# A change to a kernel

A Trainium2 kernel in raw Bass. Each change is traced through the code before it is run; then its result is given, and at the end why.

## The inputs

From the reference program:

~~~python
kernel_name = 'mk_conv_preact_d2_conv_nchw256_718ce3'
~~~

The reference program's inputs, by name, type and shape:

~~~text
x: float32 [4, 256, 64, 64]
L0_conv_w_off: float32 [27, 256, 3, 3]
L0_conv_b_off: float32 [27]
L0_conv_w_conv: float32 [256, 256, 3, 3]
L1_conv_w1: float32 [256, 256, 3, 3]
L1_conv_gamma1: float32 [256]
L1_conv_beta1: float32 [256]
L1_conv_w2: float32 [256, 256, 3, 3]
L1_conv_gamma2: float32 [256]
L1_conv_beta2: float32 [256]
~~~

## The kernel

This version passes the check below. Parts that the changes do not touch are left out, as marked.

~~~python
def build(nc, x, w_off, b_off, w_conv, w1, w2, bn_params, ident, group_avg, sel_hl, base, out):
    import concourse.bass as bass
    from concourse import mybir
    from contextlib import ExitStack
    F32, F32R, BF16, I32 = mybir.dt.float32, mybir.dt.float32r, mybir.dt.bfloat16, mybir.dt.int32
    ALU, ACT, AX = mybir.AluOpType, mybir.ActivationFunctionType, mybir.AxisListType
    ds = bass.ds
    NB, C, H, W = 4, 256, 64, 64
    CT = C // 128
    TAPS = 9
    RC = 8
    PX = RC * W
    NR = H // RC
# ... lines 14 to 20 stand in the diff
    tbl = [nc.dram_tensor(f"quads{b}", (QP, QP, 4, C), F32).ap() for b in range(NB)]
    x1_d = nc.dram_tensor("x1", (NB, C, H, W), F32).ap()
    h1_d = nc.dram_tensor("h1", (NB, C, H, W), F32).ap()
    def rows_of(t, b, r0, n):
        v = t.rearrange("b (t c) h w -> b c t h w", c=128)
        return v[ds(b, 1), :, :, ds(r0, n), :].rearrange("b c t h w -> (b c) t (h w)")
    def flat(ap):
        return ap.rearrange("p t h w -> p t (h w)")
    outer = ExitStack()
    names = ExitStack()
    def sem(n):
        return names.enter_context(nc.semaphore(n))
    def need(eng, s, v):
        if not isinstance(v, int) or v > 0:
            eng.wait_ge(s, v)
    s_held = sem("held")
    def hold(eng, s, v):
        if isinstance(v, int) and v <= 0:
            return
        eng.wait_ge(s, v)
        eng.sem_inc(s_held, 1)
    def sb(stack, n, shape, dt=F32):
        return stack.enter_context(nc.sbuf_tensor(n, shape, dt))
# ... lines 44 to 50 stand in the diff
        class Chunk:
            def __init__(self, b, r, r_half, p, first, last):
                self.b, self.r, self.p, self.first, self.last = b, r, p, first, last
                self.n, self.half = b * NR + r, b * (NR // 2) + r_half
# ... lines 55 to 60 stand in the diff
                emit(2 * j + 1, j, 1, False, False)
                emit(2 * j + 2, j + 1, 0, False, False)
            emit(NR - 1, NR // 2 - 1, 1, False, True)
        one = ExitStack()
        with one:
            G = sb(one, "G", [128, RING, 4 * C])
# ... lines 67 to 73 stand in the diff
            pf = sb(one, "pf", [128, 2, 2, CT, 10, W + 2], F32R)
            yT = sb(one, "yT", [128, PT, C])
            om_c = sb(one, "om_c", [64, PX])
            om = sb(one, "om", [128, PT, 27])
# ... lines 78 to 80 left out
            mk = sb(one, "mk", [128, 3, PT * TAPS])
# ... lines 82 to 85 left out
            xres = sb(one, "xres", [128, 2, CT, PX])
            x1c = sb(one, "x1c", [128, CT, PX])
            h1c = sb(one, "h1c", [128, CT, PX])
            idn = sb(one, "idn", [128, 128])
            gavg = sb(one, "gavg", [128, 128])
# ... lines 91 to 103 stand in the diff
            wmm = sb(one, "wmm", [2, 4])
            wall = sb(one, "wall", [128, 8])
            psA = ps(one, "psA", [128, 512])
            psX = ps(one, "psX", [128, 512])
# ... lines 108 to 124 stand in the diff
            s_gnst, s_gnmm, s_gnv, s_gnsq, s_gnok = sem("gn_moments"), sem("gn_group_sums"), sem("gn_var"), sem("gn_sqrt"), sem("gn_ready")
            s_gch, s_gsum = sem("gn_step"), sem("gn_aggregated")
            CREDIT = 2
            o_load = [sem(f"o_x_loaded{i}") for i in range(2)]
            o_y, o_hi, o_split, o_conv = sem("o_y_ready"), sem("o_hi_ready"), sem("o_split_ready"), sem("o_conv_done")
            o_tr, o_yt, o_tw = sem("o_y_transposed"), sem("o_yT_ready"), sem("o_table_written")
            o_omc, o_om, o_sig, o_ix, o_idx = sem("o_om_evacuated"), sem("o_om_turned"), sem("o_om_ready"), sem("o_index_step"), sem("o_index_ready")
            d_pick, d_qpick = sem("d_weights_picked"), sem("d_rows_picked")
            d_g = [sem(f"d_gathered{i}") for i in range(RING)]
            d_m0, d_mac, d_tr, d_st, d_conv = sem("d_first_corner"), sem("d_mac_done"), sem("d_transposed"), sem("d_st_ready"), sem("d_conv_done")
            d_xl = [sem(f"d_xres_loaded{i}") for i in range(2)]
            d_x1, d_stat, d_store = sem("d_x1_ready"), sem("d_stats_done"), sem("d_x1_stored")
# ... lines 137 to 157 stand in the diff
            def _(sp):
                for dst, src in ((idn[:], ident), (gavg[:], group_avg), (selhl[:], sel_hl),
                                 (base_s[:].rearrange("p r i -> p (r i)"), base.rearrange("p r i -> p (r i)")),
                                 (raw_off, w_off.rearrange("(t c) k j -> c t k j", c=128)),
                                 (gb[:], bn_params)):
# ... lines 163 to 218 stand in the diff
                            for dy in range(2):
                                for dx in range(2):
                                    dst = tbl[o.b][ds(o.r * RC + h + 1 - dy, PT, step=2), 1 - dx:1 - dx + W, 2 * dy + dx, :]
                                    sp.dma_start(dst.rearrange("t x c -> x t c"),
                                                 yT[64 * h:64 * h + 64, :, :]).then_inc(o_tw, 16)
# ... lines 224 to 230 left out
            def _(pool):
                pool.memset(ones[:], 1.0).then_inc(s_zero, 1)
                pool.memset(boff[:], 0.0).then_inc(s_zero, 1)
                pool.memset(xf[:], 0.0).then_inc(s_zero, 1)
# ... lines 235 to 244 stand in the diff
                    pool.tensor_copy(quad_c[:, d.p, :], quad[:, ds(d.r, 1), :].rearrange("p r i -> p (r i)")).then_inc(d_qpick, 1)
                    hold(pool, d_qpick, d.n + 1)
                    for i in range(NG):
                        if i % PT == RING % PT:
                            hold(pool, d_tr, TAPS * d.n + (i - RING) // PT + 1 + CREDIT)
                        pool.indirect_dma_start(
                            out=G[:, i % RING, :], out_offset=None, in_=tbl[d.b].rearrange("y x q c -> (y x) (q c)"),
                            in_offset=bass.IndirectOffsetOnAxis(ap=quad_c[:, d.p, i:i + 1], axis=0)).then_inc(d_g[i % RING], 16)
                schedule(pool, emit)
            @block.scalar
# ... lines 255 to 315 stand in the diff
                    act.activation(ST[:, k % 3], psT[:], ACT.Copy).then_inc(d_st, 1)
                for free in (f_h, d_m0):
                    act.sem_inc(free, CREDIT)
                schedule(act, emit)
            @block.vector
            def _(dve):
                count = [0]
                def step(ins):
# ... lines 324 to 329 stand in the diff
                step(dve.tensor_copy(woff[:, :, :, 0:27], raw_off))
# ... lines 331 to 337 stand in the diff
                    step(dve.tensor_reduce(wst[:, 2:3], raw, AX.X, ALU.min))
                    dve.tensor_scalar(wst[:, 2:3], wst[:, 2:3], -1.0, None, ALU.mult).then_inc(s_wtr, 1)
                    dve.wait_ge(s_wrd, 2 * m + 1)
# ... lines 341 to 348 left out
                    step(dve.tensor_scalar(wall[:, 4:5], wall[:, 4:5], 1.0 / 3.0, None, ALU.mult))
                    step(dve.tensor_tensor(wall[:, 5:6], wall[:, 2:3], wall[:, 4:5], ALU.add))
# ... lines 351 to 389 stand in the diff
                    rows = slice(c.top, c.top + c.rows)
                    for t in range(CT):
# ... lines 392 to 402 left out
                def finish_deform(b, r, n, p, half):
                    dve.wait_ge(d_conv, TAPS * (n + 1))
                    dve.wait_ge(d_xl[p], 16 * (half + 1))
                    need(dve, d_store, 16 * n)
                    dve.tensor_tensor(x1c[:], psD[:], xres[:, p], ALU.add).then_inc(d_x1, 1)
                    need(dve, d_x1, n + 1 + CREDIT)
# ... lines 409 to 421 stand in the diff
                        ins.then_inc(o_ix, 1)
                        c0[0] = c0[0] + 1
# ... lines 424 to 442 left out
                    for q in range(4):
                        ins = dve.tensor_tensor(kt(w4[:, q, :]), kt(mk[:, 1 + q // 2, :]), yx((P, Lf)[q % 2], 1), ALU.mult)
                    go(ins)
                    go(dve.scalar_tensor_tensor(kt(mk[:, 1, :]), yx(Fl, 0), float(QP), yx(Fl, 1), ALU.mult, ALU.add))
# ... lines 447 to 453 stand in the diff
                        dve.tensor_copy(wts_c[:, d.p, :], wts[:, ds(d.r, 1), :].rearrange("p r i -> p (r i)")).then_inc(d_pick, 1)
                        dve.wait_ge(d_pick, d.n + 1)
                    for k in range(TAPS):
                        if d:
                            for q in range(1, 4):
                                for t in range(PT):
# ... lines 460 to 514 stand in the diff
                        for t in range(CT):
                            for part in range(2):
                                ins = pe.matmul(acc[:, oc, :].rearrange("p (h w) -> p h w", h=RC), w[:, t, tap, oc * m:(oc + 1) * m],
                                                pad[:, c.p, part, t, dy:dy + RC, dx:dx + W],
                                                start=(first and t == 0 and part == 0), stop=(last and t == CT - 1 and part == 1))
                    return ins
                def deform_tap(d, k):
# ... lines 522 to 524 left out
                    for oc in range(CT):
                        for t in range(CT):
# ... lines 527 to 536 stand in the diff
                            for t in range(PT):
                                for c in range(CT):
                                    ins = pe.transpose(psT[:, c, t * 128:(t + 1) * 128],
                                                       G[:, (PT * k + t) % RING, c * 128:(c + 1) * 128], idn[:])
                            ins.then_inc(d_tr, 1)
                            if k > 0:
                                deform_tap(d, k - 1)
# ... lines 544 to 576 stand in the diff
        two = ExitStack()
        names2 = ExitStack()
        with two, names2:
# ... lines 580 to 586 stand in the diff
            XN = 2 * CT * 10 * W
            xg = flat_work[:, 0:XN].rearrange("p (q t h w) -> p q t h w", q=2, t=CT, h=10)
            bn2_stats = sb(two, "bn2_stats", [128, CT, NCH, 6])
            mv2 = sb(two, "mv2", [128, CT, 2])
            sq = sb(two, "sq", [128, CT])
# ... lines 592 to 598 stand in the diff
            e_lh = [sem2(f"e_h1_loaded{i}") for i in range(4)]
            e_st = [sem2(f"e_out_stored{i}") for i in range(4)]
            e_r1, e_mac, e_r2, e_sum = (sem2(n) for n in ("e_relu1", "e_mixed", "e_relu2", "e_out_ready"))
# ... lines 602 to 608 left out
                def emit(c):
                    hold(sp, g_split, c.n - 1 + CR)
                    sp.dma_start(flat(xg[:, c.p, :, c.top:c.top + c.rows, :]), rows_of(h1_d, c.b, c.y0, c.rows)).then_inc(g_load[c.p], 16)
# ... lines 612 to 626 left out
                def emit(c):
                    hold(pool, g_hi, c.n + 1)
                    rows = slice(c.top, c.top + c.rows)
                    if c.first or c.last:
                        edge = 0 if c.first else 9
                        for t in range(CT):
                            pool.memset(pg[:, c.p, 1, t, edge, 1:W + 1].bitcast(F32), 0.0)
                            pool.memset(pg[:, c.p, 0, t, edge, 1:W + 1].bitcast(F32), 0.0)
                    for t in range(CT):
                        i = pool.tensor_tensor(pg[:, c.p, 1, t, rows, 1:W + 1], xg[:, c.p, t, rows, :],
                                               pg[:, c.p, 0, t, rows, 1:W + 1].bitcast(F32), ALU.subtract)
                    i.then_inc(g_split, 1)
# ... lines 639 to 653 left out
                def emit(c):
                    act.wait_ge(g_load[c.p], 16 * (c.half + 1))
                    act.wait_ge(g_conv, c.n - 1 + CR)
                    rows = slice(c.top, c.top + c.rows)
                    for t in range(CT):
                        act.activation(pg[:, c.p, 0, t, rows, 1:W + 1], xg[:, c.p, t, rows, :], ACT.Relu,
                                       bias=bias_b[:, 0, t:t + 1], scale=scale_b[:, 0, t:t + 1])
                    for t in range(CT):
                        i = act.activation(xg[:, c.p, t, rows, :], xg[:, c.p, t, rows, :], ACT.Relu,
                                           bias=bias_b[:, 0, t:t + 1], scale=scale_b[:, 0, t:t + 1])
                    i.then_inc(g_hi, 1)
# ... lines 665 to 687 left out
            def _(dve):
                def batch_norm(m, stats):
# ... lines 690 to 696 left out
                    dve.wait_ge(g_bch, 4 * m + 2)
                    dve.tensor_tensor(scale_b[:, m, :], sq[:], gb[:, 2 * m, :], ALU.mult).then_inc(g_bch, 1)
                    dve.wait_ge(g_bch, 4 * m + 3)
                    dve.tensor_tensor(bias_b[:, m, :], mv2[:, :, 0], scale_b[:, m, :], ALU.mult).then_inc(g_bch, 1)
# ... lines 701 to 707 stand in the diff
                    dve.tensor_copy(dst, psG[:, c.p]).then_inc(g_h, 1)
                    for t in range(CT):
                        i = dve.bn_stats(bn2_stats[:, t, ds(c.n, 1), :].rearrange("p r s -> p (r s)"), psG[:, c.p, t, :])
                    i.then_inc(g_stat, 1)
# ... lines 712 to 717 left out
                with dve.Fori(0, NCH // 4) as j:
# ... lines 719 to 730 left out
                        mix(u)
                        add_x1(u - 1)
# ... lines 733 to 739 stand in the diff
                    for tap in range(TAPS):
                        dy, dx = tap // 3, tap % 3
# ... lines 742 to 748 stand in the diff
                    i.then_inc(g_conv, 1)
                pe.sem_inc(g_conv, CR)
# ... lines 751 to 770 left out
    ins = {"x": np.asarray(x), "w_off": by_input(L0_conv_w_off), "b_off": np.asarray(L0_conv_b_off),
           "w_conv": by_input(L0_conv_w_conv), "w1": by_input(L1_conv_w1), "w2": by_input(L1_conv_w2),
           "bn_params": params, "ident": eye, "group_avg": group, "sel_hl": sel, "base": grid}
# ... lines 774 to 779 left out
~~~

## The check

Each version is built for the chip and then run in the instruction-level simulator with its race detector on. The run must end, and the outputs must be finite and agree with the reference within bounds. A version can fail by a data race, a semaphore race, a deadlock, NaN or inf, wrong values, a read of memory that it has not written, or a refusal by the build. The simulator fills memory that was never written with NaN and refuses most reads of bytes that still belong to an earlier tile. The race detector takes semaphore waits and drains, with what follows from them, as order. Queue order serves between TensorE's matmuls and transposes, except in the row-tile case below; on another engine it does not order a compute instruction's write after an earlier compute instruction's read, whatever the distance. It also counts as data races, when nothing orders them, two engines on one PSUM bank and 32-partition quadrant, reads included; two matmuls from different row tiles of one tiling mode into one bank and quadrant; and two Pool instructions in which different Q7 cores both read or both write the same 16 partitions, the cores being counted from each operand's start partition. A wait on an engine's compute instruction covers its earlier compute instructions. Most reads of SBUF or PSUM bytes last written under another tensor's name are refused, padding included.

## Change 1, to the kernel above

~~~diff
--- before.py
+++ after.py
@@ -14,7 +14,7 @@
     NCH = NB * NR
     PT = PX // 128
     NG = TAPS * PT
-    RING = 9
+    RING = 12
     QP = 65
     NW = CT * TAPS * C
     EPS = 1e-5
@@ -44,7 +44,7 @@
     def ps(stack, n, shape, dt=F32):
         return stack.enter_context(nc.psum_tensor(n, shape, dt))
     with outer, names:
-        q2b = sb(outer, "q2b", [128, CT, TAPS, C], BF16)
+        qw = sb(outer, "qw", [128, CT, TAPS, C], F32R)
         bn1_stats = sb(outer, "bn1_stats", [128, CT, NCH, 6])
         gb = sb(outer, "gb", [128, 4, CT])
         eps_t = sb(outer, "eps_t", [128, 1])
@@ -55,6 +55,8 @@
                 self.top = 1 if first else 0
                 self.rows = 10 - (1 if first else 0) - (1 if last else 0)
                 self.y0 = r * RC - (0 if first else 1)
+            def before(self):
+                return Chunk(self.b, self.r - 1, self.half - self.b * (NR // 2) - (1 - self.p), 1 - self.p, False, False)
         def walk(eng, emit):
             emit(0, 0, 0, True, False)
             with eng.Fori(0, NR // 2 - 1) as j:
@@ -67,7 +69,6 @@
             ST = sb(one, "ST", [128, 3, CT, PX])
             wconv = sb(one, "wconv", [128, CT, TAPS, C])
             woff = sb(one, "woff", [128, CT, TAPS, 64], F32R)
-            q1 = sb(one, "q1", [128, CT, TAPS, C], F32R)
             xo = sb(one, "xo", [128, 2, CT, 10, W])
             xf = sb(one, "xf", [128, 2, CT, 10, W])
             po = sb(one, "po", [128, 2, 2, CT, 10, W + 2], F32R)
@@ -91,13 +92,14 @@
             selhl = sb(one, "selhl", [64, 27])
             boff = sb(one, "boff", [64, 1])
             ones = sb(one, "ones", [128, 128])
-            st0 = sb(one, "st0", [128, NB, CT, NR, 6])
+            xz = sb(one, "xz", [128, 2, CT, PX])
+            st0 = sb(one, "st0", [128, CT, NR, 6])
             st1 = sb(one, "st1", [128, CT, NR, 6])
-            mv = sb(one, "mv", [128, NB * CT, 2])
-            gm = sb(one, "gm", [128, NB * CT, 2])
-            gsq = sb(one, "gsq", [128, NB * CT])
-            sc0 = sb(one, "sc0", [128, NB, CT])
-            bi0 = sb(one, "bi0", [128, NB, CT])
+            mv = sb(one, "mv", [128, CT, 2])
+            gm = sb(one, "gm", [128, CT, 2])
+            gsq = sb(one, "gsq", [128, CT])
+            sc0 = sb(one, "sc0", [128, CT])
+            bi0 = sb(one, "bi0", [128, CT])
             sc1 = sb(one, "sc1", [128, CT])
             bi1 = sb(one, "bi1", [128, CT])
             wst = sb(one, "wst", [128, 4])
@@ -108,17 +110,18 @@
             psT = ps(one, "psT", [128, CT, PX])
             psD = ps(one, "psD", [128, CT, PX])
             psF = ps(one, "psF", [128, CT, PX])
-            ps_yT, ps_om, ps_gn, ps_w = psX[:, 0:C], psX[:, 256:256 + PT * 27], psX[:, 384:400], psX[:, 404:412]
+            ps_yT, ps_om = psX[:, 0:C], psX[:, 256:256 + PT * 27]
+            ps_gn = psF[:, 0, 0:2 * CT]
+            ps_w_row, ps_w = psD[0:2, 0, 0:128], psD[:, 1, 0:8]
             stage = G[:, 0:5, :].rearrange("p s c -> p (s c)")[:, 0:NW]
-            stage_g = G[:, 5:9, :].rearrange("p s c -> p (s c)")
+            tmpq = G[:, 5:10, :].rearrange("p s c -> p (s c)")[:, 0:NW]
             raw_off = ST[:, 0, :, :].rearrange("p t x -> p (t x)")[:, 0:CT * TAPS * 27].rearrange(
                 "p (t k j) -> p t k j", t=CT, k=TAPS)
-            tmpq = wconv[:, :, :, :].rearrange("p t k o -> p (t k o)")
             zero_sb = xf[:, 0, :, :, :].rearrange("p t h w -> p (t h w)")[:, 0:2 * C]
             s_const, s_zero, s_edge, s_wraw = sem("const_loaded"), sem("zeros_set"), sem("edges_written"), sem("wraw_loaded")
             s_wconv = sem("wconv_loaded")
-            s_sx = [sem(f"stat_x_loaded{i}") for i in range(2)]
-            s_sxd = sem("stat_x_done")
+            z_load = [sem(f"z_x_loaded{i}") for i in range(2)]
+            z_stat = sem("z_stats_done")
             s_init = sem("init_steps")
             s_tern, s_wtr, s_wrd, s_wbc = sem("ternary_done"), sem("w_transposed"), sem("w_reduced"), sem("w_broadcast")
             s_woff = sem("woff_split")
@@ -137,21 +140,14 @@
             f_load = [sem(f"f_x1_loaded{i}") for i in range(2)]
             f_y, f_hi, f_split, f_conv = sem("f_y_ready"), sem("f_hi_ready"), sem("f_split_ready"), sem("f_conv_done")
             f_h, f_stat, f_store = sem("f_h1_ready"), sem("f_stats_done"), sem("f_h1_stored")
-            def schedule(eng, emit, tail=None):
-                def slot(s, do_o, do_d, do_f):
+            def schedule(eng, emit):
+                for s in range(-2, NB + 1):
                     def at(r, rh, p, first, last):
-                        c = lambda b: Chunk(b, r, rh, p, first, last)
-                        emit(s, c(s + 1) if do_o else None, c(s) if do_d else None, c(s - 1) if do_f else None)
+                        emit(s, *(Chunk(b, r, rh, p, first, last) if 0 <= b < NB else None for b in (s + 2, s + 1, s, s - 1)))
                     walk(eng, at)
-                slot(-1, True, False, False)
-                slot(0, True, True, False)
-                for s in range(1, NB - 1):
-                    slot(s, True, True, True)
-                slot(NB - 1, False, True, True)
-                slot(NB, False, False, True)
-            NSX = NB * NR
-            O_TAPS = {2: [0, 1], 3: [2, 3], 4: [4, 5], 5: [6, 7], 6: [8]}
-            F_TAPS = {4: [0, 1], 5: [2, 3], 6: [4, 5], 7: [6, 7], 8: [8]}
+            O_TAPS = {1: [0, 1], 2: [2, 3], 3: [4], 4: [5, 6], 5: [7], 6: [8]}
+            F_TAPS = {2: [0], 3: [1, 2], 4: [3], 5: [4, 5], 6: [6], 7: [7, 8]}
+            NORMS = [(0, 0), (0, 1), (0, 2), (1, 0), (0, 3), (1, 1), (1, 2), (1, 3)]
             IXS = 13
             block = one.enter_context(nc.Block())
             @block.sync
@@ -163,56 +159,57 @@
                     sp.dma_start(dst, src).then_inc(s_const, 16)
                 sp.wait_ge(s_zero, 2)
                 sp.dma_start(boff[0:27, :], b_off.rearrange("(a o) -> a o", o=1)).then_inc(s_const, 16)
-                xs = x.rearrange("b (t c) (r h) w -> b r c t (h w)", c=128, h=RC)
-                for i in range(2):
-                    sp.dma_start(stage_g[:, i * 1024:(i + 1) * 1024].rearrange("p (t x) -> p t x", t=CT),
-                                 xs[0, i]).then_inc(s_sx[i], 16)
-                sp.dma_start(stage, w1.rearrange("(t c) k o -> c t (k o)", c=128)).then_inc(s_wraw, 16)
-                for n in range(2, NSX):
-                    sp.wait_ge(s_sxd, n - 1)
-                    sp.dma_start(stage_g[:, (n % 2) * 1024:(n % 2 + 1) * 1024].rearrange("p (t x) -> p t x", t=CT),
-                                 xs[n // NR, n % NR]).then_inc(s_sx[n % 2], 16)
-                edges = 0
-                sp.wait_ge(s_zero, 6)
-                for dsts in ([tbl[b][y, :, 2 * q:2 * q + 2, :].rearrange("x q c -> x (q c)")
-                              for b in range(NB) for y, q in ((0, 0), (QP - 1, 1))],
-                             [tbl[b][:, xx, q, :] for b in range(NB) for xx, q in ((0, 0), (0, 2), (QP - 1, 1), (QP - 1, 3))]):
-                    need(sp, s_edge, 16 * edges)
-                    for d in dsts:
+                sp.sem_inc(f_store, CREDIT)
+                sp.wait_ge(z_stat, CREDIT)
+                def load_z(z):
+                    hold(sp, z_stat, z.n - 1 + CREDIT)
+                    sp.dma_start(xz[:, z.p], rows_of(x, z.b, z.r * RC, RC)).then_inc(z_load[z.p], 16)
+                def one_time_loads():
+                    sp.dma_start(stage, w1.rearrange("(t c) k o -> c t (k o)", c=128)).then_inc(s_wraw, 16)
+                    sp.dma_start(wconv[:].rearrange("p t k o -> p t (k o)"),
+                                 w_conv.rearrange("(t c) k o -> c t (k o)", c=128)).then_inc(s_wconv, 16)
+                    table_border()
+                def table_border():
+                    sp.wait_ge(s_zero, 6)
+                    rows = [tbl[b][y, :, 2 * q:2 * q + 2, :].rearrange("x q c -> x (q c)") for b in range(NB) for y, q in ((0, 0), (QP - 1, 1))]
+                    cols = [tbl[b][:, xx, q, :] for b in range(NB) for xx, q in ((0, 0), (0, 2), (QP - 1, 1), (QP - 1, 3))]
+                    for d in rows:
                         sp.dma_start(d, zero_sb[0:QP, 0:d.shape[1]]).then_inc(s_edge, 16)
-                        edges += 1
-                sp.wait_ge(s_edge, 16 * edges)
-                sp.wait_ge(s_tern, 1)
-                sp.dma_start(stage, w2.rearrange("(t c) k o -> c t (k o)", c=128)).then_inc(s_wraw, 16)
-                sp.wait_ge(s_tern, 2)
-                sp.dma_start(wconv[:].rearrange("p t k o -> p t (k o)"),
-                             w_conv.rearrange("(t c) k o -> c t (k o)", c=128)).then_inc(s_wconv, 16)
-                sp.sem_inc(f_store, CREDIT)
+                    sp.wait_ge(s_edge, 16 * len(rows))
+                    for d in cols:
+                        sp.dma_start(d, zero_sb[0:QP, 0:d.shape[1]]).then_inc(s_edge, 16)
                 def store_x1(b, r, n):
                     hold(sp, d_x1, n + 1 + CREDIT)
                     sp.dma_start(rows_of(x1_d, b, r * RC, RC), x1c[:]).then_inc(d_store, 16)
-                def emit(s, o, d, f):
-                    if d:
-                        hold(sp, d_x1, d.n - 1 + CREDIT)
-                        sp.dma_start(xres[:, d.p], rows_of(x, d.b, d.r * RC, RC)).then_inc(d_xl[d.p], 16)
+                def load_f(f):
+                    hold(sp, f_split, f.n - 1 + CREDIT)
+                    sp.dma_start(flat(xf[:, f.p, :, f.top:f.top + f.rows, :]),
+                                 rows_of(x1_d, f.b, f.y0, f.rows)).then_inc(f_load[f.p], 16)
+                def emit(s, z, o, d, f):
                     if o:
+                        if s == -1 and o.first:
+                            one_time_loads()
                         hold(sp, o_split, o.n - 1 + CREDIT)
                         hold(sp, o_tr, PT * (o.n - 1) + CREDIT)
                         sp.dma_start(flat(xo[:, o.p, :, o.top:o.top + o.rows, :]),
                                      rows_of(x, o.b, o.y0, o.rows)).then_inc(o_load[o.p], 16)
-                    if d and not (isinstance(d.n, int) and d.n == 0):
-                        if d.first:
-                            store_x1(d.b - 1, NR - 1, d.n - 1)
-                        else:
-                            store_x1(d.b, d.r - 1, d.n - 1)
-                    if f:
-                        if f.first and isinstance(s, int) and s == NB:
-                            store_x1(NB - 1, NR - 1, NCH - 1)
-                        if f.first:
-                            hold(sp, d_store, 16 * (f.n + NR))
-                        hold(sp, f_split, f.n - 1 + CREDIT)
-                        sp.dma_start(flat(xf[:, f.p, :, f.top:f.top + f.rows, :]),
-                                     rows_of(x1_d, f.b, f.y0, f.rows)).then_inc(f_load[f.p], 16)
+                    if f and not f.first:
+                        load_f(f)
+                    if d:
+                        hold(sp, d_x1, d.n - 1 + CREDIT)
+                        sp.dma_start(xres[:, d.p], rows_of(x, d.b, d.r * RC, RC)).then_inc(d_xl[d.p], 16)
+                    if z:
+                        load_z(z)
+                    if d and not d.first:
+                        store_x1(d.b, d.r - 1, d.n - 1)
+                    if f and f.first:
+                        if s == 1:
+                            sp.wait_ge(s_edge, 16 * 6 * NB)
+                        store_x1(s - 1, NR - 1, f.n + NR - 1)
+                        hold(sp, d_store, 16 * (f.n + NR))
+                        load_f(f)
+                        if s == NB:
+                            sp.dma_start(stage, w2.rearrange("(t c) k o -> c t (k o)", c=128)).then_inc(s_wraw, 16)
                     if o:
                         hold(sp, o_yt, PT * (o.n + 1))
                         for h in range(2):
@@ -235,10 +232,13 @@
                 pool.memset(po[:].bitcast(F32), 0.0).then_inc(s_zero, 1)
                 pool.memset(pf[:].bitcast(F32), 0.0).then_inc(s_zero, 1)
                 pool.memset(eps_t[:], EPS).then_inc(s_zero, 1)
-                def emit(s, o, d, f):
+                def emit(s, z, o, d, f):
                     if not d:
                         return
                     if d.first:
+                        if s == 0:
+                            pool.wait_ge(s_tern, 1)
+                            pool.wait_ge(s_edge, 16 * 6 * NB)
                         hold(pool, o_tw, 128 * (d.n + NR))
                     hold(pool, o_idx, d.n + 1)
                     hold(pool, d_tr, TAPS * (d.n - 1) + CREDIT)
@@ -255,61 +255,70 @@
             def _(act):
                 act.wait_ge(s_zero, 6)
                 act.wait_ge(s_woff, 1)
-                act.wait_ge(s_gnv, 1)
-                act.activation(gsq[:], gsq[:], ACT.Sqrt, bias=eps_t[:, 0:1]).then_inc(s_gnsq, 1)
-                act.wait_ge(s_gnok, 1)
                 act.wait_ge(s_const, 112)
-                act.wait_ge(s_edge, 384)
-                def emit(s, o, d, f):
+                def group_sqrt(norm):
+                    act.wait_ge(s_gnv, NORMS.index(norm) + 1)
+                    act.activation(gsq[:], gsq[:], ACT.Sqrt, bias=eps_t[:, 0:1]).then_inc(s_gnsq, 1)
+                def om_evac(o):
+                    act.wait_ge(o_conv, o.n + 1 + CREDIT)
+                    act.activation(om_c[:], psA[0:64, :], ACT.Identity, bias=boff[:, 0:1], scale=1.0).then_inc(o_omc, 1)
+                def om_turned(o):
+                    act.wait_ge(o_om, o.n + 1)
+                    need(act, o_idx, o.n)
+                    act.activation(om[:].rearrange("p t j -> p (t j)"), ps_om, ACT.Copy).then_inc(o_sig, 1)
+                    act.activation(mk[:, 0, :].rearrange("p (t k) -> p t k", t=PT),
+                                   ps_om.rearrange("p (t j) -> p t j", t=PT)[:, :, 18:27], ACT.Sigmoid).then_inc(o_sig, 1)
+                def emit(s, z, o, d, f):
                     for k in range(TAPS):
                         if f and f.first and k == 1:
-                            act.wait_ge(s_gnv, f.b + 2)
-                            act.activation(gsq[:, 0:CT], gsq[:, 0:CT], ACT.Sqrt, bias=eps_t[:, 0:1]).then_inc(s_gnsq, 1)
+                            group_sqrt((1, f.b))
                         if d:
                             if k == 0:
                                 act.wait_ge(d_pick, d.n + 1)
                             for t in range(PT):
                                 i = PT * k + t
-                                act.wait_ge(d_g[i % RING], 16 * (4 * d.n + i // RING + 1))
+                                act.wait_ge(d_g[i % RING], 16 * (NG // RING * d.n + i // RING + 1))
                                 g = G[:, i % RING, 0:C]
                                 act.activation(g, g, ACT.Copy, scale=wts_c[:, d.p, i:i + 1]).then_inc(d_m0, 1)
                             if k > 0:
                                 st_evac(d, k - 1)
-                        if o and k == 1:
+                        if o and k == 0:
                             hold(act, o_load[o.p], 16 * (o.half + 1))
+                            if o.first:
+                                act.wait_ge(s_gnok, NORMS.index((0, o.b)) + 1)
                             for t in range(CT):
                                 v = xo[:, o.p, t, o.top:o.top + o.rows, :]
-                                i = act.activation(v, v, ACT.Identity, bias=bi0[:, ds(o.b, 1), t], scale=sc0[:, ds(o.b, 1), t])
+                                i = act.activation(v, v, ACT.Identity, bias=bi0[:, t:t + 1], scale=sc0[:, t:t + 1])
                             i.then_inc(o_y, 1)
-                        if o and 4 <= k < 4 + PT:
-                            need(act, o_tr, PT * o.n + k - 3 + CREDIT)
-                            if k == 4:
+                            if not o.first:
+                                om_evac(o.before())
+                        if o and k == 2 and not o.first:
+                            om_turned(o.before())
+                        if o and 3 <= k < 3 + PT:
+                            act.wait_ge(o_tr, PT * o.n + k - 2 + CREDIT)
+                            if k == 3:
                                 need(act, o_tw, 128 * o.n)
-                            act.activation(yT[:, k - 4, :], ps_yT, ACT.Copy).then_inc(o_yt, 1)
-                        if f and k == 3:
+                            act.activation(yT[:, k - 3, :], ps_yT, ACT.Copy).then_inc(o_yt, 1)
+                        if f and k == 1:
                             if f.first:
-                                act.wait_ge(s_gnok, f.b + 2)
-                            act.wait_ge(f_load[f.p], 16 * (f.half + 1))
+                                act.wait_ge(s_gnok, NORMS.index((1, f.b)) + 1)
+                            hold(act, f_load[f.p], 16 * (f.half + 1))
                             for t in range(CT):
                                 v = xf[:, f.p, t, f.top:f.top + f.rows, :]
                                 i = act.activation(v, v, ACT.Identity, bias=bi1[:, t:t + 1], scale=sc1[:, t:t + 1])
                             i.then_inc(f_y, 1)
-                    if o:
-                        need(act, o_conv, o.n + 1 + CREDIT)
-                        act.activation(om_c[:], psA[0:64, :], ACT.Identity, bias=boff[:, 0:1], scale=1.0).then_inc(o_omc, 1)
+                        if f and k == 8:
+                            act.wait_ge(f_conv, f.n + 1 + CREDIT)
+                            act.wait_ge(f_store, 16 * f.n + CREDIT)
+                            act.wait_ge(f_stat, f.n + CREDIT)
+                            act.activation(h1c[:], psF[:], ACT.Copy).then_inc(f_h, 1)
                     if d:
                         st_evac(d, TAPS - 1)
-                    if f:
-                        act.wait_ge(f_conv, f.n + 1 + CREDIT)
-                        act.wait_ge(f_store, 16 * f.n + CREDIT)
-                        act.wait_ge(f_stat, f.n + CREDIT)
-                        act.activation(h1c[:], psF[:], ACT.Copy).then_inc(f_h, 1)
-                    if o:
-                        act.wait_ge(o_om, o.n + 1)
-                        need(act, o_idx, o.n)
-                        act.activation(om[:].rearrange("p t j -> p (t j)"), ps_om, ACT.Copy).then_inc(o_sig, 1)
-                        act.activation(mk[:, 0, :].rearrange("p (t k) -> p t k", t=PT),
-                                       ps_om.rearrange("p (t j) -> p t j", t=PT)[:, :, 18:27], ACT.Sigmoid).then_inc(o_sig, 1)
+                    if o and o.last:
+                        om_evac(o)
+                        om_turned(o)
+                    if z and z.last:
+                        group_sqrt((0, z.b))
                 def st_evac(d, k):
                     need(act, d_tr, TAPS * d.n + k + 1 + CREDIT)
                     need(act, d_conv, TAPS * d.n + k - 2)
@@ -324,6 +333,8 @@
                     ins.then_inc(s_init, 1)
                     count[0] += 1
                     dve.wait_ge(s_init, count[0])
+                for free in (f_split, o_split, d_x1, d_mac, z_stat, f_stat):
+                    dve.sem_inc(free, CREDIT)
                 dve.wait_ge(s_const, 112)
                 dve.wait_ge(s_zero, 6)
                 step(dve.memset(woff[:].bitcast(F32), 0.0))
@@ -331,7 +342,7 @@
                 for t in range(CT):
                     i = dve.tensor_tensor(woff[:, t, :, 32:59], raw_off[:, t], woff[:, t, :, 0:27].bitcast(F32), ALU.subtract)
                 i.then_inc(s_woff, 1)
-                def ternary(m, raw, q):
+                def ternary(m, raw):
                     dve.wait_ge(s_wraw, 16 * (m + 1))
                     dve.tensor_reduce(wst[:, 0:1], raw, AX.X, ALU.add)
                     dve.tensor_reduce(wst[:, 1:2], raw, AX.X, ALU.max)
@@ -351,39 +362,31 @@
                     step(dve.tensor_tensor(wall[:, 6:7], wall[:, 1:2], wall[:, 4:5], ALU.subtract))
                     step(dve.tensor_scalar(tmpq, raw, wall[:, 3:4], wall[:, 6:7], ALU.subtract, ALU.is_gt))
                     step(dve.tensor_scalar(raw, raw, wall[:, 3:4], wall[:, 5:6], ALU.subtract, ALU.is_lt))
-                    dve.tensor_tensor(q, tmpq, raw, ALU.subtract).then_inc(s_tern, 1)
-                ps_w_row = psX[0:2, 0:128]
-                ternary(0, stage, q1[:].rearrange("p t k o -> p (t k o)"))
-                for n in range(NSX):
-                    dve.wait_ge(s_sx[n % 2], 16 * (n // 2 + 1))
-                    for t in range(CT):
-                        i = dve.bn_stats(st0[:, n // NR, t, n % NR, :],
-                                         stage_g[:, (n % 2) * 1024 + t * 512:(n % 2) * 1024 + (t + 1) * 512])
-                    i.then_inc(s_sxd, 1)
-                dve.wait_ge(s_sxd, NSX)
-                for i in range(NB * CT):
-                    ins = dve.bn_aggr(mv[:, i, :], st0[:, i // CT, i % CT].rearrange("p r s -> p (r s)"))
-                step(ins)
+                def ternary_out():
+                    dve.tensor_tensor(qw[:].rearrange("p t k o -> p (t k o)"), tmpq, stage, ALU.subtract).then_inc(s_tern, 1)
                 GS = 5
-                def group_norm(c, k, scale, bias):
-                    mean, var = mv[:, 0:k, 0], mv[:, 0:k, 1]
-                    dve.tensor_tensor(gsq[:, 0:k], mean, mean, ALU.mult).then_inc(s_gch, 1)
+                def group_norm(norm, stats, scale, bias):
+                    c = NORMS.index(norm)
+                    for t in range(CT):
+                        ins = dve.bn_aggr(mv[:, t, :], stats[:, t].rearrange("p r s -> p (r s)"))
+                    ins.then_inc(s_gsum, 1)
+                    dve.wait_ge(s_gsum, c + 1)
+                    mean, var = mv[:, :, 0], mv[:, :, 1]
+                    dve.tensor_tensor(gsq[:], mean, mean, ALU.mult).then_inc(s_gch, 1)
                     dve.wait_ge(s_gch, GS * c + 1)
-                    dve.tensor_tensor(var, var, gsq[:, 0:k], ALU.add).then_inc(s_gnst, 1)
+                    dve.tensor_tensor(var, var, gsq[:], ALU.add).then_inc(s_gnst, 1)
                     dve.wait_ge(s_gnmm, c + 1)
-                    dve.tensor_copy(gm[:, 0:k, :].rearrange("p k m -> p (k m)"), ps_gn[:, 0:2 * k]).then_inc(s_gch, 1)
+                    dve.tensor_copy(gm[:].rearrange("p k m -> p (k m)"), ps_gn).then_inc(s_gch, 1)
                     dve.wait_ge(s_gch, GS * c + 2)
-                    dve.tensor_tensor(gsq[:, 0:k], gm[:, 0:k, 0], gm[:, 0:k, 0], ALU.mult).then_inc(s_gch, 1)
+                    dve.tensor_tensor(gsq[:], gm[:, :, 0], gm[:, :, 0], ALU.mult).then_inc(s_gch, 1)
                     dve.wait_ge(s_gch, GS * c + 3)
-                    dve.tensor_tensor(gsq[:, 0:k], gm[:, 0:k, 1], gsq[:, 0:k], ALU.subtract).then_inc(s_gch, 1)
+                    dve.tensor_tensor(gsq[:], gm[:, :, 1], gsq[:], ALU.subtract).then_inc(s_gch, 1)
                     dve.wait_ge(s_gch, GS * c + 4)
-                    dve.tensor_scalar(gsq[:, 0:k], gsq[:, 0:k], 0.0, None, ALU.max).then_inc(s_gnv, 1)
+                    dve.tensor_scalar(gsq[:], gsq[:], 0.0, None, ALU.max).then_inc(s_gnv, 1)
                     dve.wait_ge(s_gnsq, c + 1)
-                    dve.reciprocal(scale, gsq[:, 0:k]).then_inc(s_gch, 1)
+                    dve.reciprocal(scale, gsq[:]).then_inc(s_gch, 1)
                     dve.wait_ge(s_gch, GS * c + 5)
-                    dve.scalar_tensor_tensor(bias, gm[:, 0:k, 0], -1.0, scale, ALU.mult, ALU.mult).then_inc(s_gnok, 1)
-                group_norm(0, NB * CT, sc0[:].rearrange("p b t -> p (b t)"), bi0[:].rearrange("p b t -> p (b t)"))
-                ternary(1, stage, q2b[:].rearrange("p t k o -> p (t k o)"))
+                    dve.scalar_tensor_tensor(bias, gm[:, :, 0], -1.0, scale, ALU.mult, ALU.mult).then_inc(s_gnok, 1)
                 def split(c, src, pad, y, hi, done, conv):
                     dve.wait_ge(y, c.n + 1)
                     dve.wait_ge(conv, c.n - 1 + CREDIT)
@@ -409,13 +412,11 @@
                     for t in range(CT):
                         i = dve.bn_stats(st1[:, t, ds(r, 1), :].rearrange("p r s -> p (r s)"), x1c[:, t, :])
                     i.then_inc(d_stat, 1)
-                def gn1(b):
-                    hold(dve, d_stat, NR * (b + 1))
-                    for t in range(CT):
-                        ins = dve.bn_aggr(mv[:, t, :], st1[:, t].rearrange("p r s -> p (r s)"))
-                    ins.then_inc(s_gsum, 1)
-                    dve.wait_ge(s_gsum, b + 1)
-                    group_norm(b + 1, CT, sc1[:], bi1[:])
+                def take_stats(z):
+                    dve.wait_ge(z_load[z.p], 16 * (z.half + 1))
+                    for t in range(CT):
+                        i = dve.bn_stats(st0[:, t, ds(z.r, 1), :].rearrange("p r s -> p (r s)"), xz[:, z.p, t, :])
+                    i.then_inc(z_stat, 1)
                 def indices(o):
                     c0 = [IXS * o.n]
                     def go(ins):
@@ -447,7 +448,7 @@
                     if not (isinstance(o.b, int) and o.b == 0):
                         dve.wait_ge(d_qpick, o.n - NR + 1)
                     dve.tensor_copy(quad[:, ds(o.r, 1), :].rearrange("p r i -> p (r i)"), mk[:, 1, :]).then_inc(o_idx, 1)
-                def emit(s, o, d, f):
+                def emit(s, z, o, d, f):
                     if d:
                         need(dve, d_mac, 3 * NG * (d.n - 1) + CREDIT)
                         need(dve, d_m0, NG * (d.n - 1) + CREDIT)
@@ -460,55 +461,57 @@
                                     i = PT * k + t
                                     g = G[:, i % RING, :]
                                     if q == 1:
-                                        need(dve, d_m0, NG * d.n + i + 1 + CREDIT)
+                                        dve.wait_ge(d_m0, NG * d.n + i + 1 + CREDIT)
                                     else:
-                                        need(dve, d_mac, 3 * NG * d.n + 3 * PT * k + PT * (q - 2) + t + 1 + CREDIT)
+                                        dve.wait_ge(d_mac, 3 * NG * d.n + 3 * PT * k + PT * (q - 2) + t + 1 + CREDIT)
                                     dve.scalar_tensor_tensor(g[:, 0:C], g[:, q * C:(q + 1) * C], wts_c[:, d.p, q * NG + i:q * NG + i + 1],
                                                              g[:, 0:C], ALU.mult, ALU.add).then_inc(d_mac, 1)
-                            if k == 0:
-                                if d.first:
-                                    if not isinstance(d.b, int) or d.b > 0:
-                                        finish_deform(d.b - 1, NR - 1, d.n - 1, 1, d.half - 1)
-                                        gn1(d.b - 1)
-                                else:
-                                    finish_deform(d.b, d.r - 1, d.n - 1, 1 - d.p, d.half if d.p else d.half - 1)
-                        elif k == 0 and f and f.first and isinstance(s, int) and s == NB:
-                            finish_deform(NB - 1, NR - 1, NCH - 1, 1, NCH // 2 - 1)
-                            gn1(NB - 1)
-                        if o and k == 1:
+                            if k == 0 and not d.first:
+                                finish_deform(d.b, d.r - 1, d.n - 1, 1 - d.p, d.half if d.p else d.half - 1)
+                        if k == 0 and f and f.first:
+                            finish_deform(s - 1, NR - 1, f.n + NR - 1, 1, f.half + NR // 2 - 1)
+                            dve.wait_ge(d_stat, NR * s)
+                            group_norm((1, s - 1), st1, sc1[:], bi1[:])
+                        if o and k == 0:
                             split(o, xo, po, o_y, o_hi, o_split, o_conv)
-                        if f and k == 3:
+                        if f and k == 1:
                             split(f, xf, pf, f_y, f_hi, f_split, f_conv)
+                        if o and k == 2 and not o.first:
+                            indices(o.before())
+                        if z and k == 4:
+                            take_stats(z)
                     if f:
                         dve.wait_ge(f_h, f.n + 1 + CREDIT)
                         for t in range(CT):
                             ins = dve.bn_stats(bn1_stats[:, t, ds(f.n, 1), :].rearrange("p r s -> p (r s)"), h1c[:, t, :])
                         ins.then_inc(f_stat, 1)
-                    if o:
+                    if s == -1 and o.first:
+                        ternary(0, stage)
+                        ternary_out()
+                    if s == NB and f.first:
+                        ternary(1, stage)
+                    if o and o.last:
                         indices(o)
-                for free in (f_split, o_split, d_x1, d_mac):
-                    dve.sem_inc(free, CREDIT)
-                dve.sem_inc(f_stat, CREDIT)
+                    if z and z.last:
+                        dve.wait_ge(z_stat, NR * (s + 3) + CREDIT)
+                        group_norm((0, z.b), st0, sc0[:], bi0[:])
                 schedule(dve, emit)
+                dve.wait_ge(f_conv, NCH + CREDIT)
+                ternary_out()
             @block.tensor
             def _(pe):
                 pe.wait_ge(s_zero, 6)
                 pe.wait_ge(s_const, 112)
                 def weight_extremes(m):
                     pe.wait_ge(s_wtr, 2 * m + 1)
-                    pe.transpose(psX[0:2, 0:128], wst[:, 1:3], idn[:]).then_inc(s_wrd, 1)
+                    pe.transpose(ps_w_row, wst[:, 1:3], idn[:]).then_inc(s_wrd, 1)
                     pe.wait_ge(s_wtr, 2 * m + 2)
                     pe.matmul(ps_w[:, 0:1], ones[:], wst[:, 0:1], start=True, stop=True)
                     pe.matmul(ps_w[:, 1:3], ones[0:2, :], wmm[:, 1:3], start=True, stop=True).then_inc(s_wrd, 1)
-                def group_sums(c, k):
-                    pe.wait_ge(s_gnst, c + 1)
-                    pe.matmul(ps_gn[:, 0:2 * k], gavg[:], mv[:, 0:k, :].rearrange("p k m -> p (k m)"), start=True, stop=True).then_inc(s_gnmm, 1)
-                weight_extremes(0)
-                group_sums(0, NB * CT)
-                weight_extremes(1)
-                pe.wait_ge(s_woff, 1)
-                pe.wait_ge(s_tern, 2)
-                pe.wait_ge(s_wconv, 16)
+                def group_sums(norm, h1_chunks):
+                    need(pe, f_h, h1_chunks + CREDIT)
+                    pe.wait_ge(s_gnst, NORMS.index(norm) + 1)
+                    pe.matmul(ps_gn, gavg[:], mv[:].rearrange("p k m -> p (k m)"), start=True, stop=True).then_inc(s_gnmm, 1)
                 def conv_tap(c, pad, w, acc, tap, first, last, m):
                     dy, dx = tap // 3, tap % 3
                     for oc in range(acc.shape[1]):
@@ -527,10 +530,20 @@
                             ins = pe.matmul(psD[:, oc, :], wconv[:, t, k, oc * 128:(oc + 1) * 128], ST[:, k % 3, t, :],
                                             start=(k == 0 and t == 0), stop=(k == TAPS - 1 and t == CT - 1))
                     ins.then_inc(d_conv, 1)
-                def emit(s, o, d, f):
+                def turn_om(o):
+                    pe.wait_ge(o_omc, o.n + 1)
+                    need(pe, o_yt, PT * (o.n + 1))
+                    for t in range(PT):
+                        ins = pe.matmul(ps_om[:, t * 27:(t + 1) * 27], om_c[:, t * 128:(t + 1) * 128], selhl[:], start=True, stop=True)
+                    ins.then_inc(o_om, 1)
+                def emit(s, z, o, d, f):
+                    if s == -1 and o.first:
+                        pe.wait_ge(s_woff, 1)
+                    if s == 0 and d.first:
+                        pe.wait_ge(s_wconv, 16)
                     for k in range(TAPS):
                         if f and f.first and k == 1:
-                            group_sums(s, CT)
+                            group_sums((1, f.b), f.n)
                         if d:
                             need(pe, d_mac, 3 * NG * d.n + 3 * PT * (k + 1) + CREDIT)
                             need(pe, d_st, TAPS * d.n + k)
@@ -544,33 +557,41 @@
                         if o:
                             for tap in O_TAPS.get(k, []):
                                 if tap == 0:
-                                    need(pe, o_split, o.n + 1 + CREDIT)
+                                    pe.wait_ge(o_split, o.n + 1 + CREDIT)
                                     need(pe, o_omc, o.n)
                                 ins = conv_tap(o, po, woff, psA[0:64, :].rearrange("p (o x) -> p o x", o=1), tap, tap == 0, tap == TAPS - 1, 64)
                                 if tap == TAPS - 1:
                                     ins.then_inc(o_conv, 1)
-                            if 3 <= k < 3 + PT:
-                                need(pe, o_yt, PT * o.n + k - 3)
+                            if k == 1 and not o.first:
+                                turn_om(o.before())
+                            if k == 2:
+                                need(pe, o_sig, 2 * o.n)
+                            if 2 <= k < 2 + PT:
+                                need(pe, o_yt, PT * o.n + k - 2)
                                 for c in range(CT):
                                     ins = pe.transpose(ps_yT[:, c * 128:(c + 1) * 128],
-                                                       xo[:, o.p, c, 1 + 2 * (k - 3):3 + 2 * (k - 3), :].rearrange("p h w -> p (h w)"), idn[:])
+                                                       xo[:, o.p, c, 1 + 2 * (k - 2):3 + 2 * (k - 2), :].rearrange("p h w -> p (h w)"), idn[:])
                                 ins.then_inc(o_tr, 1)
                         if f:
                             for tap in F_TAPS.get(k, []):
                                 if tap == 0:
+                                    if s == 1 and f.first:
+                                        pe.wait_ge(s_tern, 1)
                                     pe.wait_ge(f_split, f.n + 1 + CREDIT)
                                     pe.wait_ge(f_h, f.n + CREDIT)
-                                ins = conv_tap(f, pf, q1, psF, tap, tap == 0, tap == TAPS - 1, 128)
+                                ins = conv_tap(f, pf, qw, psF, tap, tap == 0, tap == TAPS - 1, 128)
                                 if tap == TAPS - 1:
                                     ins.then_inc(f_conv, 1)
                     if d:
                         deform_tap(d, TAPS - 1)
-                    if o:
-                        pe.wait_ge(o_omc, o.n + 1)
-                        need(pe, o_sig, 2 * o.n)
-                        for t in range(PT):
-                            ins = pe.matmul(ps_om[:, t * 27:(t + 1) * 27], om_c[:, t * 128:(t + 1) * 128], selhl[:], start=True, stop=True)
-                        ins.then_inc(o_om, 1)
+                    if s == -1 and o.first:
+                        weight_extremes(0)
+                    if s == NB and f.first:
+                        weight_extremes(1)
+                    if o and o.last:
+                        turn_om(o)
+                    if z and z.last:
+                        group_sums((0, z.b), f.n + 1 if f else 0)
                 for free in (f_conv, o_conv, o_tr, d_tr):
                     pe.sem_inc(free, CREDIT)
                 schedule(pe, emit)
@@ -580,7 +601,6 @@
             def sem2(n):
                 return names2.enter_context(nc.semaphore(n))
             h2 = sb(two, "h2", [128, CT, NCH * PX])
-            q2 = sb(two, "q2", [128, CT, TAPS, C], F32R)
             work = sb(two, "work", [128, 6, CT * PX])
             pg = sb(two, "pg", [128, 2, 2, CT, 10, W + 2], F32R)
             flat_work = work[:].rearrange("p s x -> p (s x)")
@@ -592,7 +612,7 @@
             scale_b = sb(two, "scale_b", [128, 2, CT])
             bias_b = sb(two, "bias_b", [128, 2, CT])
             psG = ps(two, "psG", [128, 2, CT, PX])
-            g_q, g_zero, g_ag, g_sq, g_bn, g_bch = (sem2(n) for n in ("q2_ready", "borders_zero", "bn_moments", "bn_sqrt", "bn_ready", "bn_step"))
+            g_zero, g_ag, g_sq, g_bn, g_bch = (sem2(n) for n in ("borders_zero", "bn_moments", "bn_sqrt", "bn_ready", "bn_step"))
             g_load = [sem2(f"g_h1_loaded{i}") for i in range(2)]
             g_y, g_hi, g_split, g_conv, g_h, g_stat = (sem2(n) for n in ("g_y", "g_hi", "g_split", "g_conv", "g_h2", "g_stats"))
             e_lx = [sem2(f"e_x1_loaded{i}") for i in range(2)]
@@ -701,7 +721,6 @@
                     dve.wait_ge(g_bch, 4 * m + 4)
                     dve.tensor_tensor(bias_b[:, m, :], gb[:, 2 * m + 1, :], bias_b[:, m, :], ALU.subtract).then_inc(g_bn, 1)
                 batch_norm(0, bn1_stats)
-                dve.tensor_copy(q2[:].rearrange("p t k o -> p (t k o)"), q2b[:].rearrange("p t k o -> p (t k o)")).then_inc(g_q, 1)
                 def emit(c):
                     dve.wait_ge(g_conv, c.n + 1 + CR)
                     dst = h2[:, :, ds(c.n * PX, PX)]
@@ -733,7 +752,6 @@
                     add_x1(3)
             @block2.tensor
             def _(pe):
-                pe.wait_ge(g_q, 1)
                 def emit(c):
                     pe.wait_ge(g_split, c.n + 1 + CR)
                     pe.wait_ge(g_stat, c.n - 1 + CR)
@@ -742,7 +760,7 @@
                         for oc in range(CT):
                             for t in range(CT):
                                 for part in range(2):
-                                    i = pe.matmul(psG[:, c.p, oc, :].rearrange("p (h w) -> p h w", h=RC), q2[:, t, tap, oc * 128:(oc + 1) * 128],
+                                    i = pe.matmul(psG[:, c.p, oc, :].rearrange("p (h w) -> p h w", h=RC), qw[:, t, tap, oc * 128:(oc + 1) * 128],
                                                   pg[:, c.p, part, t, dy:dy + RC, dx:dx + W],
                                                   start=(tap == 0 and t == 0 and part == 0),
                                                   stop=(tap == TAPS - 1 and t == CT - 1 and part == 1))
~~~

### Trace

1. Hunks in order.
 - RING 9→12.
 - `q2b`/`q1`/`q2` become one outer F32R `qw`; `before()` is added.
 - New `xz`; `st0`, `mv`, `gm`, `gsq`, `sc0`, `bi0` shrink to one batch.
 - `ps_gn` moves to `psF` and `ps_w*` to `psD`; `tmpq` becomes G slots 5–9.
 - `z_load`, `z_stat`; schedule slots -2..4 with batches (z,o,d,f)=(s+2,s+1,s,s-1); new tap tables; `NORMS`.
 - SP: z loads, one-time loads, border, store order, late w2.
 - Pool: two added waits.
 - ACT: offset evacuation one chunk late.
 - DVE: statistics per batch, ternary moved.
 - PE: the same moves.
 - Second phase: `g_q` goes, `qw` is read.

2. Is there space? A G slot is 4·256·4 = 4096 B, so G grows by 12288. `q1` and `q2b` free 27648, `qw` takes 18432, `xz` takes 8192, and the statistics shrink by about 1300; the net is about +10 KiB. Printed tensors sum: G 49152, ST 12288, wconv 18432, woff 4608, xo+xf 20480, po+pf 42240, yT 4096, om_c/om/mk 2912, xres 8192, x1c+h1c 8192, idn+gavg+ones 1536, xz 8192, qw 18432, bn1_stats 1536, st0+st1 768. That is 201056 B against about 208 KiB. The index and weight tensors stand in left-out lines, so the total cannot be closed; about 11.8 KB remains for them. PSUM is unchanged at 1+1+2+2+2 = 8 banks.

3. Does the ring of 12 hold? Pool waits at `i % 4 == 0` for `9n + (i-12)//4 + 1 + 2`. i=0 gives 9n-2 real transposes, so chunk n-1 taps 0..6 are done; slots 0..3 were last used by its i=24..27, tap 6. i=12 waits 9n+3, tap 0 of this chunk. ACT waits `16*(3n + i//12 + 1)`, and 36/12 = 3 uses per slot. Counts agree.

4. First use of G by gathers: ternary 0 uses stage (slots 0–4) and `tmpq` (5–9, 5120 ≥ 4608 elements). Pool's `pool.wait_ge(s_tern, 1)` covers the last read of both. For w2, SP loads only after `hold(sp, d_store, 16*(f.n+NR))` at s=4, value 16·32; this follows d_x1, which follows the last `d_conv`, so every G read is past.

5. `before()`: p=1, r=2j+1, half part j gives r=2j, half part j. p=0, r=2j+2, part j+1 gives part j. Last r=7, part 3 gives 6, part 3. Correct.

6. Does the late offset path collide in psX's bank? PE k=1 `turn_om(before)` needs `o_yt` 4n, so ACT has read the earlier yT blocks. PE k=2 waits `o_sig` 2n before `ps_yT` is written, so ACT's reads of `ps_om` are done. k=3..5 wait `o_yt` 4n+1..3. For the last chunk `turn_om(o)` follows 4(n+1), and the next slot's k=2 waits 2n. psA tap 0 waits `o_omc` n; `om_c` is overwritten only after a conv that PE queues behind the earlier `turn_om`.

7. Do these waits form a cycle? PE k=2 needs ACT's `om_turned` at k=2. That needs `o_om` from PE k=1, `st_evac(d,1)` from PE k=1 transposes, and indices of chunk n-2 from the previous emission. DVE `indices(before)` at k=2 needs ACT k=2 and, past batch 0, Pool's `d_qpick` of the previous emission. ACT k=3 needs `o_tr` 4n+1+2 from PE k=2. No edge turns back.

8. Norm order: (0,0) ends s=-2, (0,1) s=-1, (0,2) s=0, (1,0) begins s=1, (0,3) ends s=1, then (1,1), (1,2), (1,3). It equals `NORMS`, on ACT and PE too. `z_stat` wait is 8(s+3)+2: 10 at s=-2, all eight chunks. `d_stat` 8s is right for batch s-1.

9. Could DVE overwrite `gm` while the previous bias instruction still reads it, as between (0,2) and (1,0)? No `s_gnok` wait stands on DVE there, but `dve.wait_ge(s_gsum, c+1)` waits on a later DVE instruction, which covers it. `mv` is rewritten only after `s_gnmm`. `st0` reuse is covered by the same `s_gsum`. `sc0`/`bi0` are rewritten at slot end after `split` waited for ACT's last `o_y`; `sc1`/`bi1` after `f_y`.

10. `ps_gn` in psF: at s=1 end, `group_sums((0,3), f.n+1)` waits `f_h` 8+2, ACT's last psF read. The next PE write there is (1,1)'s sum behind `s_gnst`, a DVE instruction after the `ps_gn` copy. (1,b) waits f.n+2 evacuations. Conv tap 0 at k=2 follows `f_split`, after DVE's copy. The Trainium skill's PSUM page makes any two engines on one bank and quadrant a collision, reads included; these waits separate them. In psD, extremes 0 precede any deform, and extremes 1 follow DVE's final `finish_deform`.

11. Slot start, s=1 first: SP issues o, xres and z loads before blocking on the store of x1 row 7. DVE k=0 does macs, `finish_deform`, then the norm. It needs PE k=1's sum, whose PE k=0 needs only those macs, and ACT's sqrt at the top of k=1; ACT k=0 needs `s_gnok` (0,2), computed at s=0's end. ACT f at k=1 then needs the load SP issues after the store. No cycle; at s=4 the same without d.

12. `zero_sb` lives in xf: 65 partitions, 512 of 1280 elements, zeroed by Pool. Borders are 8 rows plus 16 columns, 24·16 = 384. `load_f` at s=1 follows `s_edge` 384, and Pool waits 384 before gathering. Rows finish (128) before overlapping columns. Interior table writes avoid border cells.

13. Moved waits: PE takes `s_woff` at s=-1, `s_wconv` at s=0 and `s_tern` at s=1; ACT's `s_woff` protects `raw_off` in ST. Indices of r-1 write `quad`/`wts` after `d_qpick` and `d_pick` of that row. xz reuse follows `z_stat` n-1+2, which is n-1 chunks of statistics, so the same half is free.

14. `qw` rewrite: DVE waits `f_conv` 32+2, all readers done, then writes 32-bit F32R. Ternary 1 left stage and `tmpq` in G, untouched at s=4. Does the removed `g_q` leave PE's read open? PE waits `g_split`, from Pool after `g_hi`, from ACT, which uses scale and bias made by DVE instructions later in its queue than the `qw` write; a wait on those covers it. ACT's wait on `g_bn` is left out.

15. Weighing: nothing printed fails. Space is the unproven total, and the riskiest new access is `ps_gn` sharing psF, closed by `need(pe, f_h, h1_chunks + CREDIT)` and the `s_gnst` wait. The forecast is a pass.

Verdict before the run: it passes the check (chance of passing: 79 in 100).

### Result

The version passed the check.

## Why change 1 passed

A near version failed with a data race:

~~~text
PsumBankConflict: PSUM bank conflict (core 0): Activation READ(psX) and the earlier PE WRITE(psX) both use PSUM bank 1, partitions 0-31, and nothing orders them: the earlier instruction is PE instruction #70 and engine Activation is only synchronized with PE instructions through #60.
Prior Instruction I-14346 :  PE Matmult out=[dt.float32@psX_set+128:[[512, 128], [1, 128]]] in=[dt.float32@idn_set:[[128, 128], [1, 128]], dt.float32@xo_set+1984:[[2560, 128], [1, 128]]] start_tensor_calc=True stop_tensor_calc=True is_transpose=True tile_size=(128, 128) tile_position=(0, 0)  update:S[o_y_transposed]++1
[cut]
~~~

From that version to this one (the hunks that bear on the fault; 4 others are left out):

~~~diff
--- before.py
+++ after.py
@@ -531,5 +533,5 @@
                 def turn_om(o):
                     pe.wait_ge(o_omc, o.n + 1)
-                    need(pe, o_sig, 2 * o.n)
+                    need(pe, o_yt, PT * (o.n + 1))
                     for t in range(PT):
                         ins = pe.matmul(ps_om[:, t * 27:(t + 1) * 27], om_c[:, t * 128:(t + 1) * 128], selhl[:], start=True, stop=True)
@@ -563,4 +565,6 @@
                             if k == 1 and not o.first:
                                 turn_om(o.before())
+                            if k == 2:
+                                need(pe, o_sig, 2 * o.n)
                             if 2 <= k < 2 + PT:
                                 need(pe, o_yt, PT * o.n + k - 2)
~~~

The tightest place is psX. Its single bank holds both `ps_yT` and `ps_om`, and the offset path now runs one chunk late. In chunk n, PE turns the offsets of chunk n-1 at k=1. At k=2 it writes `ps_yT`, while ACT reads `ps_om` in `om_turned(o.before())`. What separates them is `if k == 2:` with `need(pe, o_sig, 2 * o.n)`: both of ACT's `o_sig` increments for chunk n-1 must have arrived before the transposes.

The near version put only `need(pe, o_sig, 2 * o.n)` inside `turn_om`. There o is chunk n-1, so the value was 2(n-1), which says nothing of the read in progress. Its message fits: PE wrote psX+128 from xo_set+1984, and 1280 + 640 + 64 = 1984 is half 1, c=1, row 1, the k=2 transpose. The ACT read is not printed in full. It is likely `ps_om`, since the `ps_yT` read waits on `o_tr`.

The opposite direction is held by `act.wait_ge(o_tr, PT * o.n + k - 2 + CREDIT)` and the `o_yt` waits. The deciding rule, two engines on one bank and quadrant with reads included, is in the message and on the Trainium skill's PSUM page.

On a chip. No chip run of this version is shown, and a pass in the simulator leaves that open.

The trace in hindsight. The forecast was right. Step 6 decided it: it set `o_sig` 2n before `ps_yT` is written, the line the near version lacked, though step 15 ranked `ps_gn` in psF as riskier. Step 10 is false in "(1,b) waits f.n+2 evacuations": the semaphore value is f.n+2, of which 2 is ACT's credit, so f.n evacuations. The result settles the space total left open in step 2, whose sum of printed tensors also omits the small ones such as `selhl` and `wall`, about 0.3 KB. Step 14 rested on ACT's left-out `g_bn` wait, and step 10's `f_split` order on the left-out part of `split`.

To carry over. When a consumer is moved one chunk later and shares a PSUM bank with another tile, check that the next writer of that bank waits for the delayed read, with the count of the delayed chunk and not of the one before.
